# A change to a kernel

A Trainium2 kernel in Tile for eight cores. Each change is traced through the code before it is run; then its result is given, and at the end why.

## The inputs

From the reference program:

~~~python
kernel_name = 'mk_seq_postln_d1_jaxref_r8_0f6d5a'
~~~

The reference program's inputs, by name, type and shape, before any split over the cores:

~~~text
L0_attn_x: bfloat16 [2, 1024, 512]
L0_attn_Wq: bfloat16 [512, 512]
L0_attn_Wk: bfloat16 [512, 128]
L0_attn_Wv: bfloat16 [512, 128]
L0_attn_Wo: bfloat16 [512, 512]
L0_ffn_gate_w: bfloat16 [16, 512]
L0_ffn_w_gate_up: bfloat16 [16, 256, 512]
L0_ffn_w_down: bfloat16 [16, 512, 128]
L0_ffn_shared_w_gate_up: bfloat16 [1024, 512]
L0_ffn_shared_w_down: bfloat16 [512, 512]
~~~

## The kernel

This version passes the check below.

~~~python
import numpy as np
import ml_dtypes
from contextlib import ExitStack
import concourse.bass as bass
from concourse import mybir
BF = mybir.dt.bfloat16
F16 = mybir.dt.float16
F32 = mybir.dt.float32
ACTF = mybir.ActivationFunctionType
ALU = mybir.AluOpType
PSUM = bass.MemoryType.PSUM
ALL = ("core_a", "core_b", "hbm")
GROUPS = [list(range(8))]
S = 1024
D = 512
EPS = 1e-5
def input_shard_spec():
    return {
        "L0_attn_x": ("core_a", None, None),
        "L0_ffn_w_gate_up": (ALL, None, None),
        "L0_ffn_w_down": (ALL, None, None),
        "L0_ffn_shared_w_gate_up": (ALL, None),
        "L0_ffn_shared_w_down": (ALL, None),
    }
def _tables():
    inv = 1.0 / 10000.0 ** (np.arange(0, 16, 2, dtype=np.float64) / 16)
    ang = np.arange(S, dtype=np.float64)[None, :] * inv[:, None]
    cos, sin = np.cos(ang), np.sin(ang)
    tab = np.zeros((32, S), np.float64)
    for d in range(16):
        tab[d] = cos[d // 2]
        tab[16 + d] = sin[d // 2] * (1.0 if d % 2 == 0 else -1.0)
    tab = np.tile(tab, (4, 1)).astype(np.float16)
    p = np.arange(128)[:, None]
    i = np.arange(32)[None, :]
    per = []
    for c in range(4):
        mask = (p <= 4 * i + c).astype(ml_dtypes.bfloat16).view(np.float16)
        per.append(np.concatenate([tab[:, 256 * c : 256 * c + 256], tab[:, c::4], mask], 1))
    ident = np.eye(128)
    perm = np.zeros((128, 128))
    for j in range(4):
        for d in range(16):
            perm[32 * j + d, 32 * j + d] = 1
            perm[32 * j + 16 + (d ^ 1), 32 * j + d] = 1
            perm[32 * j + (d ^ 1), 32 * j + 16 + d] = 1
            perm[32 * j + 16 + d, 32 * j + 16 + d] = 1
    cst = np.concatenate([ident, perm], 1).astype(ml_dtypes.bfloat16)
    return np.ascontiguousarray(np.stack(per)), cst
def kernel(tc, ins, outs):
    nc = tc.nc
    x, Wq, Wk, Wv, Wo = (ins["L0_attn_" + n] for n in ("x", "Wq", "Wk", "Wv", "Wo"))
    gate_w, wgu, wd, sgu, sd = (
        ins["L0_ffn_" + n] for n in ("gate_w", "w_gate_up", "w_down", "shared_w_gate_up", "shared_w_down")
    )
    out = outs[0]
    per, cst = _tables()
    per_d = nc.inline_tensor(per, name="per_c")
    cst_d = nc.inline_tensor(cst, name="cst_c")
    pid = nc.partition_id()
    c = pid % 4
    ab = pid // 4
    with ExitStack() as st:
        const = st.enter_context(tc.tile_pool(name="const", bufs=1))
        work = st.enter_context(tc.tile_pool(name="work", bufs=2))
        early_cm = tc.tile_pool(name="early", bufs=1)
        early = early_cm.__enter__()
        misc = st.enter_context(tc.tile_pool(name="misc", bufs=2, space=PSUM))
        ybank = st.enter_context(tc.tile_pool(name="ybank", bufs=1, space=PSUM))
        start_cm = tc.tile_pool(name="start", bufs=5, space=PSUM, reuse_waits="tile")
        startp = start_cm.__enter__()
        st.enter_context(tc.manual_schedule(engines={mybir.EngineType.PE, mybir.EngineType.Pool}))
        def mt(shape, dt=F32):
            return misc.tile(shape, dt, tag="m", name="m")
        def ps_tile(shape, dt=F32):
            return startp.tile(shape, dt, tag="p", name="p")
        kg = [const.tile([128, 8, 256], F16, name=f"kg{G}") for G in range(2)]
        vg = const.tile([128, 8, 256], F16, name="vg")
        gs = const.tile([128, 8, 768], BF, name="gs")
        ge = [const.tile([128, 8, 1536], BF, name=f"ge{e}") for e in range(2)]
        every = [const.tile([128, 8, D], BF, name="ev0")] + [
            const.tile([128, 8, D // 2], BF, name=f"ev{h}") for h in (1, 2)
        ]
        shared = [kg[0], vg, kg[1], gs, *ge, *every]
        cc = st.enter_context(
            tc.collective(replica_groups=GROUPS, shared_outs=[t[:] for t in shared], sems=9)
        )
        def allgather(n, src):
            dst = shared[n]
            inc = cc.remote_dma_broadcast_einops(
                dst[:], src, remote_sem=cc.sems[n], repeat="R p f -> S p R f"
            )
            cc.wait_inc(cc.sems[n], inc, acquire=[dst[:]])
        cs = const.tile([128, 256], BF, name="cs")
        nc.scalar.dma_start(out=cs[:], in_=cst_d[:, :])
        ident, perm = cs[:, 0:128], cs[:, 128:256]
        wk = early.tile([128, 4, 128], BF, name="wk")
        nc.scalar.dma_start(out=wk[:], in_=Wk[:, :].rearrange("(k p) n -> p k n", p=128))
        xk = early.tile([128, 2, D], BF, name="xk")
        nc.sync.dma_start(
            out=xk[:], in_=x[0, :, :].rearrange("(c b p) h -> c p b h", c=4, p=128)[bass.ds(c, 1)].squeeze(0)
        )
        pc = const.tile([128, 544], F16, name="pc")
        nc.gpsimd.dma_start(out=pc[:], in_=per_d[:, :, :][bass.ds(c, 1)].squeeze(0))
        tk, tq, mk = pc[:, 0:256], pc[:, 256:512], pc[:, 512:544].bitcast(BF)
        xo = const.tile([128, 2, D], BF, name="xo")
        nc.gpsimd.dma_start(
            out=xo[:], in_=x[0, :, :].rearrange("(t p c) h -> c p t h", c=4, p=128)[bass.ds(c, 1)].squeeze(0)
        )
        wv = early.tile([128, 4, 128], BF, name="wv")
        nc.sync.dma_start(out=wv[:], in_=Wv[:, :].rearrange("(k p) n -> p k n", p=128))
        wq = early.tile([128, 4, 512], BF, name="wq")
        nc.sync.dma_start(out=wq[:], in_=Wq[:, :].rearrange("(k p) n -> p k n", p=128))
        sgu_n = early.tile([128, D], BF, name="sgu_n")
        nc.sync.dma_start(out=sgu_n[:], in_=sgu[:, :])
        sd_n = early.tile([64, D], BF, name="sd_n")
        nc.sync.dma_start(out=sd_n[:], in_=sd[:, :])
        gu_n = early.tile([128, 4, D], BF, name="gu_n")
        nc.sync.dma_start(out=gu_n[:], in_=wgu[:, :, :].rearrange("e (b p) h -> p (e b) h", p=128))
        wd_n = early.tile([128, 8, 128], BF, name="wd_n")
        nc.sync.dma_start(out=wd_n[:], in_=wd[:, :, :].rearrange("e (b p) i -> p (e b) i", p=128))
        gw_n = early.tile([16, D], BF, name="gw_n")
        nc.sync.dma_start(out=gw_n[:], in_=gate_w[:, :])
        wo = const.tile([128, 4, D], BF, name="wo")
        nc.sync.dma_start(out=wo[:], in_=Wo[:, :].rearrange("(k p) n -> p k n", p=128))
        zz = early.tile([128, 512], BF, name="zz")
        nc.vector.memset(zz[:], 0.0)
        pw = const.tile([128, 1], F32, name="pw")
        nc.gpsimd.memset(pw[:], -0.5)
        vaug = const.tile([128, 8, 8, 32], F16, name="vaug")
        nc.gpsimd.memset(vaug[:], 1.0)
        wps = ps_tile([128, 512])
        for _ in range(9):
            nc.tensor.matmul(wps[:], zz[:, 0:128], zz[:], start=True, stop=True)
        wkd = early.tile([128, 32, 2, 16], BF, name="wkd")
        wqd = early.tile([128, 32, 2, 16, 4], BF, name="wqd")
        wkd_v = wkd[:].rearrange("p (k G j) s d -> p k G (j s d)", k=4, G=2)
        wqd_v = wqd[:].rearrange("p (k G j) s d e -> p k G e (j s d)", k=4, G=2)
        for s_, eng in ((0, nc.vector.tensor_copy), (1, nc.scalar.copy)):
            eng(wkd[:, :, s_, :], wk[:].rearrange("p k (g d) -> p (k g) d", d=16))
        def xposes(dst, src):
            ps = ps_tile([128, 2, 4, 128], BF)
            for b in range(2):
                for k in range(4):
                    nc.tensor.transpose(ps[:, b, k, :], src[:, b, 128 * k : 128 * k + 128], ident)
            dv = dst[:].rearrange("p k (b t) -> p b k t", b=2)
            nc.vector.tensor_copy(dv[:, 0], ps[:, 0])
            nc.scalar.copy(dv[:, 1], ps[:, 1])
        xkT = early.tile([128, 4, 256], BF, name="xkT")
        xposes(xkT, xk)
        kab = early.tile([128, 2, 256], F16, name="kab")
        ps = ps_tile([128, 2, 256])
        for G in range(2):
            for k in range(4):
                nc.tensor.matmul(ps[:, G, :], wkd_v[:, k, G], xkT[:, k, :], start=k == 0, stop=k == 3)
        nc.vector.tensor_mul(kab[:], ps[:], tk.unsqueeze(1).to_broadcast([128, 2, 256]))
        psv = ps_tile([128, 2, 128])
        for b in range(2):
            for k in range(4):
                nc.tensor.matmul(
                    psv[:, b, :], xkT[:, k, 128 * b : 128 * b + 128], wv[:, k, :], start=k == 0, stop=k == 3
                )
        ps = ps_tile([128, 512])
        nc.tensor.matmul(ps[:], perm, kab[:].rearrange("p G t -> p (G t)"), start=True, stop=True)
        km = [early.tile([128, 256], F16, name=f"km{G}") for G in range(2)]
        vm = early.tile([128, 256], F16, name="vm")
        nc.vector.tensor_copy(km[0][:], ps[:, 0:256])
        nc.scalar.copy(vm[:], psv[:].rearrange("p b n -> p (b n)"))
        nc.scalar.copy(km[1][:], ps[:, 256:512])
        xoT = early.tile([128, 4, 256], BF, name="xoT")
        xposes(xoT, xo)
        wq_r = wq[:].rearrange("p k (g e d) -> p (k g) d e", e=4, d=16)
        nc.gpsimd.tensor_copy(wqd[:, :, 0, :, :], wq_r)
        nc.scalar.copy(wqd[:, :, 1, :, :], wq_r)
        allgather(0, km[0][:])
        allgather(1, vm[:])
        allgather(2, km[1][:])
        ms = early.tile([128, 768], BF, name="ms")
        ps = ps_tile([128, 768], BF)
        for k in range(4):
            nc.tensor.transpose(ps[:, 128 * k : 128 * k + 128], sgu_n[:, 128 * k : 128 * k + 128], ident)
        for s in range(4):
            nc.tensor.transpose(
                ps[:, 512 + 64 * s : 576 + 64 * s], sd_n[:, 128 * s : 128 * s + 128], ident[0:64, 0:64]
            )
        nc.vector.tensor_copy(ms[:], ps[:])
        allgather(3, ms[:])
        QT = const.tile([128, 2, 4, 256], F16, name="QT")
        for G in range(2):
            for e2 in range(2):
                ps = ps_tile([128, 2, 256])
                for e in range(2):
                    for k in range(4):
                        nc.tensor.matmul(
                            ps[:, e, :], wqd_v[:, k, G, 2 * e2 + e], xoT[:, k, :], start=k == 0, stop=k == 3
                        )
                nc.vector.tensor_mul(
                    QT[:, G, 2 * e2 : 2 * e2 + 2, :], ps[:], tq.unsqueeze(1).to_broadcast([128, 2, 256])
                )
        idf = const.tile([128, 128], F32, name="idf")
        nc.vector.tensor_copy(idf[:], ident)
        ident16 = const.tile([128, 128], F16, name="ident16")
        nc.vector.tensor_copy(ident16[:], ident)
        ident16 = ident16[:]
        KT = const.tile([128, 2, S], F16, name="KT")
        ktv = KT[:].rearrange("p G (r t) -> p G r t", r=4)
        for G in range(2):
            kgb = kg[G][:].rearrange("p (a r) f -> p a r f", a=2)[:, bass.ds(ab, 1)].squeeze(1)
            nc.vector.tensor_copy(ktv[:, G], kgb)
        vgb = vg[:].rearrange("p (a r) f -> p a r f", a=2)[:, bass.ds(ab, 1)].squeeze(1)
        vgb = vgb.rearrange("p r (b g d) -> p (r b) g d", b=2, g=8)
        nc.vector.tensor_copy(vaug[:, :, :, 0:16], vgb)
        me = [early.tile([128, 1536], BF, name=f"me{e}") for e in range(2)]
        gT = const.tile([128, 4, 16], F32, name="gT")
        def expert_chunks():
            for e in range(2):
                ps = mt([128, 4, 2, 128], BF)
                for k in range(4):
                    for b in range(2):
                        nc.tensor.transpose(ps[:, k, b, :], gu_n[:, 2 * e + b, 128 * k : 128 * k + 128], ident)
                    if k == 1:
                        yield
                nc.vector.tensor_copy(me[e][:, 0:1024], ps[:].rearrange("p k b i -> p (k b i)"))
                yield
                ps = mt([128, 512], BF)
                for b in range(4):
                    nc.tensor.transpose(ps[:, 128 * b : 128 * b + 128], wd_n[:, 4 * e + b, :], ident)
                nc.vector.tensor_copy(me[e][:, 1024:1536], ps[:])
                allgather(4 + e, me[e][:])
                yield
            ps = mt([128, 4, 16], BF)
            for k in range(4):
                nc.tensor.transpose(ps[:, k, :], gw_n[:, 128 * k : 128 * k + 128], ident[0:16, 0:16])
            nc.vector.tensor_copy(gT[:], ps[:])
            yield
        sgu_g = gs[:, :, 0:512].rearrange("p r (k i) -> p r k i", k=4)
        sd_g = gs[:, :, 512:768].rearrange("p r (s h) -> p s r h", s=4)
        gu_g = [g[:, :, 0:1024].rearrange("p r (k i) -> p r k i", k=4) for g in ge]
        wd_g = [g[:, :, 1024:1536] for g in ge]
        start_cm.__exit__(None, None, None)
        def units(half):
            nkb = 4 if half == 0 else 8
            return [(half, G, kb) for G in range(2) for kb in range(nkb)]
        class Attn:
            def __init__(self, spool, pvpool):
                self.spool, self.pvpool = spool, pvpool
                self.pts = {}
            def geom(self, u):
                half, G, kb = u
                off = max(0, 32 * kb - 128 * half)
                return half, G, kb, off, 128 - off, 32 * kb >= 128 * half
            def scores(self, u, jp):
                half, G, kb, off, n, diag = self.geom(u)
                sp = self.spool.tile([128, 2, 512], F32, name="sp")
                spv = sp[:, :, 0 : 4 * n].rearrange("p a (e n) -> p a e n", e=4)
                for a in range(2):
                    j = 2 * jp + a
                    nc.tensor.matmul(
                        spv[:, a],
                        KT[32 * j : 32 * j + 32, G, 128 * kb : 128 * kb + 128],
                        QT[32 * j : 32 * j + 32, G, :, 128 * half + off : 128 * half + 128],
                        start=True,
                        stop=True,
                    )
                pt = work.tile([128, 2, 4, n], BF, name="pt", tag="pt", bufs=6, padded_shape=[128, 2, 4, 128])
                nc.scalar.activation(pt[:], spv, ACTF.Exp, scale=0.25)
                if diag:
                    nc.vector.tensor_mul(
                        pt[:, :, :, 0:32],
                        pt[:, :, :, 0:32],
                        mk.unsqueeze(1).unsqueeze(1).to_broadcast([128, 2, 4, 32]),
                    )
                self.pts[u, jp] = pt
            def values(self, u):
                half, G, kb, off, n, diag = self.geom(u)
                last = kb == (3 if half == 0 else 7)
                if kb == 0:
                    self.pv = self.pvpool.tile([128, 4, 128], F32, name="pv")
                for j in range(4):
                    nc.tensor.matmul(
                        self.pv[32 * j : 32 * j + 32, :, off:128],
                        vaug[:, kb, 4 * G + j, :],
                        self.pts[u, j // 2][:, j % 2],
                        start=kb == 0,
                        stop=last,
                    )
                if last:
                    ou = work.tile([128, 4, 128], F32, name="ou")
                    nc.vector.tensor_copy(ou[:], self.pv[:])
                    return ou
        def layernorm(dst, src, lo=0, hi=None):
            stt = work.tile([128, 6], F32, name="stt")
            nc.vector.bn_stats(stt[:], src)
            mv = work.tile([128, 2], F32, name="mv")
            nc.vector.bn_aggr(mv[:], stt[:])
            rstd = work.tile([128, 1], F32, name="rstd")
            nc.gpsimd.tensor_scalar_add(rstd[:], mv[:, 1:2], EPS)
            nc.gpsimd.tensor_tensor(rstd[:], rstd[:], pw[:], ALU.pow)
            for d, s in zip(dst, [src] if len(dst) == 1 else [src[:, 0:256], src[:, 256:512]]):
                nc.vector.tensor_scalar(d, s, mv[:, 0:1], rstd[:], ALU.subtract, ALU.mult)
        class Post:
            def __init__(self, half, alloc):
                self.half, self.alloc = half, alloc
                self.on = work.tile([128, 2, 4, 4, 16], F16, name="on")
            def norm(self, G, ou):
                ps = self.alloc([128, 4, 128], F32)
                for e in range(4):
                    nc.tensor.transpose(ps[:, e, :], ou[:, e, :], idf[:])
                pv = ps[:].rearrange("p e (j s) -> p j e s", j=4)
                rs = work.tile([128, 4, 4], F32, name="rs")
                nc.vector.reciprocal(rs[:], pv[:, :, :, 16])
                nc.vector.tensor_mul(
                    self.on[:, G], pv[:, :, :, 0:16], rs[:].unsqueeze(3).to_broadcast([128, 4, 4, 16])
                )
            def flip(self):
                of = self.on[:].rearrange("p G j e d -> p (G j e d)")
                ps = self.alloc([128, 4, 128], F16)
                idh = ident16
                for k in range(4):
                    nc.tensor.transpose(ps[:, k, :], of[:, 128 * k : 128 * k + 128], idh)
                oT = work.tile([128, 4, 128], F16, name="oT")
                nc.vector.tensor_copy(oT[:], ps[:])
                self.oT = oT
            def proj(self):
                ps = self.alloc([128, 512], F32)
                for k in range(4):
                    nc.tensor.matmul(ps[:], self.oT[:, k, :], wo[:, k, :], start=k == 0, stop=k == 3)
                r = work.tile([128, 512], F32, name="r", tag="r")
                nc.vector.tensor_add(r[:], ps[:], xo[:, self.half, :])
                self.x1 = work.tile([128, 512], F32, name="x1")
                layernorm([self.x1[:]], r[:])
            def xT(self):
                ps = self.alloc([128, 4, 128], F32)
                for k in range(4):
                    nc.tensor.transpose(ps[:, k, :], self.x1[:, 128 * k : 128 * k + 128], idf[:])
                self.x1T = work.tile([128, 4, 128], F16, name="x1T")
                x1Tf = self.x1Tf = work.tile([128, 4, 128], F32, name="x1Tf", bufs=1)
                nc.vector.tensor_copy(x1Tf[:], ps[:])
                nc.vector.tensor_copy(self.x1T[:], x1Tf[:])
            def route(self):
                lg = self.alloc([128, 16], F32)
                for k in range(4):
                    nc.tensor.matmul(lg[:], self.x1Tf[:, k, :], gT[:, k, :], start=k == 0, stop=k == 3)
                l = work.tile([128, 16], F32, name="l")
                nc.vector.tensor_copy(l[:], lg[:])
                m8 = work.tile([128, 8], F32, name="m8")
                nc.vector.max(m8[:], l[:])
                nm = work.tile([128, 1], F32, name="nm")
                nc.vector.tensor_scalar_mul(nm[:], m8[:, 0:1], -1.0)
                p = work.tile([128, 16], F32, name="p")
                nc.scalar.activation(p[:], l[:], ACTF.Exp, bias=nm[:])
                pm = work.tile([128, 16], F32, name="pm")
                den = work.tile([128, 1], F32, name="den")
                nc.vector.scalar_tensor_tensor(
                    pm[:], l[:], m8[:, 1:2], p[:], ALU.is_ge, ALU.mult, accum_out=den[:]
                )
                rd = work.tile([128, 1], F32, name="rd")
                nc.vector.reciprocal(rd[:], den[:])
                self.cb = work.tile([128, 16], BF, name="cb")
                nc.vector.tensor_scalar(self.cb[:], pm[:], rd[:], 0.5, ALU.mult, ALU.mult)
            def cT(self):
                ps = self.alloc([16, 128], BF)
                nc.tensor.transpose(ps[:], self.cb[:], ident)
                self.cbT = work.tile([16, 128], BF, name="cbT")
                nc.vector.tensor_copy(self.cbT[:], ps[:])
                self.cw = work.tile([128, 2, 8, 128], BF, name="cw")
            def cwb(self, q):
                ps = self.alloc([128, 4, 128], F32)
                for i in range(4):
                    e = 2 * (4 * (q % 2) + i) + q // 2
                    nc.tensor.matmul(ps[:, i, :], ident[0:16, e : e + 1].to_broadcast([16, 128]), self.cbT[:], start=True, stop=True)
                nc.vector.tensor_copy(self.cw[:, q // 2, 4 * (q % 2) : 4 * (q % 2) + 4, :], ps[:])
        class Ffn:
            def __init__(self, post, gpool, ypool):
                self.post, self.gpool, self.ypool = post, gpool, ypool
                self.gu = []
            def gate_up(self, batch, which, q):
                if q == 0:
                    self.gu = self.gu[:which] + [self.gpool()]
                dst = self.gu[which]
                for k in range(4):
                    if batch == 0:
                        lw = sgu_g[:, 4 * which + q, k, :]
                    else:
                        lw = gu_g[(batch - 1) // 2][:, 4 * ((batch - 1) % 2) + q, k, 128 * which : 128 * which + 128]
                    nc.tensor.matmul(
                        dst[:, 128 * q : 128 * q + 128], lw, self.post.x1T[:, k, :], start=k == 0, stop=k == 3
                    )
                if q < 3:
                    return
                if which == 0:
                    th = work.tile([128, 512], BF, name="th")
                    nc.scalar.activation(th[:], dst, ACTF.Tanh, scale=0.5)
                    self.s2 = work.tile([128, 512], BF, name="s2")
                    nc.vector.scalar_tensor_tensor(self.s2[:], th[:], 1.0, dst, ALU.add, ALU.mult)
                    return
                a = work.tile([128, 4, 128], BF, name="a")
                af = a[:].rearrange("p e t -> p (e t)")
                if batch == 0:
                    nc.vector.scalar_tensor_tensor(af, self.s2[:], 0.5, dst, ALU.mult, ALU.mult)
                else:
                    s3 = work.tile([128, 512], BF, name="s3")
                    nc.vector.tensor_mul(s3[:], self.s2[:], dst)
                    b = batch - 1
                    cwv = self.post.cw[:, b // 2, 4 * (b % 2) : 4 * (b % 2) + 4, :]
                    nc.vector.tensor_mul(af, s3[:], cwv.rearrange("p e t -> p (e t)"))
                self.a = a
            def down(self, batch, q, a):
                if batch == 0:
                    if q == 0:
                        self.y = self.ypool()
                    rhs = sd_g[:, q]
                else:
                    b = batch - 1
                    rhs = wd_g[b // 2][:, 4 * (b % 2) + q, :]
                nc.tensor.matmul(
                    self.y, a[:, q, :], rhs, start=batch == 0 and q == 0, stop=batch == 4 and q == 3
                )
            def chunks(self, p):
                side = [p.route, None, None, p.cT, None] + [lambda q=q: p.cwb(q) for q in range(4)]
                prev = None
                for batch in range(6):
                    ch = []
                    if batch < 5:
                        ch += [("g", batch, w, q) for w in range(2) for q in range(4)]
                    if prev is not None:
                        pa = prev
                        dn = [("d", batch - 1, q, pa) for q in range(4)]
                        ch = ch[0:4] + dn + ch[4:] if batch < 5 else dn
                    for i, t in enumerate(ch):
                        if t[0] == "g":
                            self.gate_up(*t[1:])
                        else:
                            self.down(*t[1:])
                        if side and i != 7 and not (t[0] == "g" and i < 3):
                            f = side.pop(0)
                            if f:
                                f()
                        yield
                    prev = self.a
            def finish(self, pieces):
                r2 = work.tile([128, 512], F32, name="r2", tag="r")
                nc.vector.tensor_add(r2[:], self.y, self.post.x1[:])
                fin = work.tile([128, 512], BF, name="fin")
                w = 512 // len(pieces)
                parts = [fin[:, w * i : w * i + w] for i in range(len(pieces))]
                layernorm(parts, r2[:])
                half = self.post.half
                for i, (n, part) in enumerate(zip(pieces, parts)):
                    allgather(n, part)
                for i, n in enumerate(pieces):
                    for b in range(2):
                        nc.sync.dma_start(
                            out=out[b, 512 * half : 512 * half + 512, w * i : w * i + w].rearrange(
                                "(p c) h -> p c h", c=4
                            ),
                            in_=shared[n][:, 4 * b : 4 * b + 4, :],
                        )
        def take(gen, n):
            for _ in range(n):
                if next(gen, "end") == "end":
                    return False
            return True
        post = [Post(0, mt), Post(1, None)]
        def ytile():
            return ybank.tile([128, 512], F32, tag="y", name="y")[:]
        fA = Ffn(post[0], lambda: mt([128, 512])[:], ytile)
        ous = []
        def filler_a():
            p = post[0]
            for st_ in (lambda: p.norm(0, ous[0]), lambda: p.norm(1, ous[1]), None, p.flip, p.proj, None, None, None, p.xT):
                if st_:
                    st_()
                yield
            yield from fA.chunks(p)
        seq = units(0) + units(1)
        n_a = len(units(0))
        ex = expert_chunks()
        fill = filler_a()
        with tc.tile_pool(name="spool", bufs=2, space=PSUM, reuse_waits="tile") as spool, tc.tile_pool(
            name="pvpool", bufs=1, space=PSUM, reuse_waits="tile"
        ) as pvpool:
            at = Attn(spool, pvpool)
            at.scores(seq[0], 0)
            at.scores(seq[0], 1)
            at.scores(seq[1], 0)
            for i, u in enumerate(seq):
                if i + 1 < len(seq):
                    at.scores(seq[i + 1], 1)
                ou = at.values(u)
                if ou is not None:
                    ous.append(ou)
                if i + 2 < len(seq):
                    at.scores(seq[i + 2], 0)
                if i < n_a - 1:
                    take(ex, 2)
                else:
                    take(fill, 2)
        with tc.tile_pool(name="xpool", bufs=5, space=PSUM, reuse_waits="tile") as xpool:
            def xt(shape, dt=F32):
                return xpool.tile(shape, dt, tag="x", name="x")
            p = post[1]
            p.alloc = xt
            p.norm(0, ous[2])
            p.norm(1, ous[3])
            take(fill, 4)
            p.flip()
            take(fill, 2)
            p.proj()
            take(fill, 12)
            p.xT()
            take(fill, 6)
            fB = Ffn(p, lambda: xt([128, 512])[:], ytile)
            while take(fill, 1):
                pass
            fA.finish([6])
            for _ in fB.chunks(p):
                pass
            fB.finish([7, 8])
        early_cm.__exit__(None, None, None)
~~~

## The check

Each version is built for the chip and then run in the instruction-level simulator with its race detector on. The run must end, and the outputs must be finite and agree with the reference within bounds. A version can fail by a data race, a semaphore race, a deadlock, NaN or inf, wrong values, a read of memory that it has not written, or a refusal by the build. The simulator fills memory that was never written with NaN and refuses most reads of bytes that still belong to an earlier tile. Tile gives a tile its slot at its first write; tiles of one tag take their slots in the order in which the code first writes them, while other ready work may be reordered; a deadlock over slots is found when the kernel is built. The race detector takes semaphore waits and drains, with what follows from them, as order. Queue order serves between TensorE's matmuls and transposes, except in the row-tile case below; on another engine it does not order a compute instruction's write after an earlier compute instruction's read, whatever the distance. It also counts as data races, when nothing orders them, two engines on one PSUM bank and 32-partition quadrant, reads included; two matmuls from different row tiles of one tiling mode into one bank and quadrant; and two Pool instructions in which different Q7 cores both read or both write the same 16 partitions, the cores being counted from each operand's start partition. A wait on an engine's compute instruction covers its earlier compute instructions. Most reads of SBUF or PSUM bytes last written under another tensor's name are refused, padding included.

## Change 1, to the kernel above

~~~diff
--- before.py
+++ after.py
@@ -6,6 +6,7 @@
 BF = mybir.dt.bfloat16
 F16 = mybir.dt.float16
 F32 = mybir.dt.float32
+E = mybir.EngineType
 ACTF = mybir.ActivationFunctionType
 ALU = mybir.AluOpType
 PSUM = bass.MemoryType.PSUM
@@ -69,7 +70,7 @@
         ybank = st.enter_context(tc.tile_pool(name="ybank", bufs=1, space=PSUM))
         start_cm = tc.tile_pool(name="start", bufs=5, space=PSUM, reuse_waits="tile")
         startp = start_cm.__enter__()
-        st.enter_context(tc.manual_schedule(engines={mybir.EngineType.PE, mybir.EngineType.Pool}))
+        st.enter_context(tc.manual_schedule(engines={E.PE, E.Pool, E.DVE, E.Activation}))
         def mt(shape, dt=F32):
             return misc.tile(shape, dt, tag="m", name="m")
         def ps_tile(shape, dt=F32):
@@ -100,17 +101,17 @@
         nc.sync.dma_start(
             out=xk[:], in_=x[0, :, :].rearrange("(c b p) h -> c p b h", c=4, p=128)[bass.ds(c, 1)].squeeze(0)
         )
+        wv = early.tile([128, 4, 128], BF, name="wv")
+        nc.sync.dma_start(out=wv[:], in_=Wv[:, :].rearrange("(k p) n -> p k n", p=128))
         pc = const.tile([128, 544], F16, name="pc")
-        nc.gpsimd.dma_start(out=pc[:], in_=per_d[:, :, :][bass.ds(c, 1)].squeeze(0))
+        nc.sync.dma_start(out=pc[:], in_=per_d[:, :, :][bass.ds(c, 1)].squeeze(0))
         tk, tq, mk = pc[:, 0:256], pc[:, 256:512], pc[:, 512:544].bitcast(BF)
+        wq = early.tile([128, 4, 512], BF, name="wq")
+        nc.sync.dma_start(out=wq[:], in_=Wq[:, :].rearrange("(k p) n -> p k n", p=128))
         xo = const.tile([128, 2, D], BF, name="xo")
-        nc.gpsimd.dma_start(
+        nc.sync.dma_start(
             out=xo[:], in_=x[0, :, :].rearrange("(t p c) h -> c p t h", c=4, p=128)[bass.ds(c, 1)].squeeze(0)
         )
-        wv = early.tile([128, 4, 128], BF, name="wv")
-        nc.sync.dma_start(out=wv[:], in_=Wv[:, :].rearrange("(k p) n -> p k n", p=128))
-        wq = early.tile([128, 4, 512], BF, name="wq")
-        nc.sync.dma_start(out=wq[:], in_=Wq[:, :].rearrange("(k p) n -> p k n", p=128))
         sgu_n = early.tile([128, D], BF, name="sgu_n")
         nc.sync.dma_start(out=sgu_n[:], in_=sgu[:, :])
         sd_n = early.tile([64, D], BF, name="sd_n")
@@ -138,43 +139,65 @@
         wqd_v = wqd[:].rearrange("p (k G j) s d e -> p k G e (j s d)", k=4, G=2)
         for s_, eng in ((0, nc.vector.tensor_copy), (1, nc.scalar.copy)):
             eng(wkd[:, :, s_, :], wk[:].rearrange("p k (g d) -> p (k g) d", d=16))
+        wqd_g = wqd[:].rearrange("p (k G j) s d e -> p G s k j d e", k=4, G=2)
+        wq_g = wq[:].rearrange("p k (G j e d) -> p G k j d e", G=2, j=4, e=4)
+        def dup_q(eng, G, s_):
+            for k in range(4):
+                eng(wqd_g[:, G, s_, k], wq_g[:, G, k])
         def xposes(dst, src):
-            ps = ps_tile([128, 2, 4, 128], BF)
-            for b in range(2):
-                for k in range(4):
-                    nc.tensor.transpose(ps[:, b, k, :], src[:, b, 128 * k : 128 * k + 128], ident)
-            dv = dst[:].rearrange("p k (b t) -> p b k t", b=2)
-            nc.vector.tensor_copy(dv[:, 0], ps[:, 0])
-            nc.scalar.copy(dv[:, 1], ps[:, 1])
+            for b, eng in ((0, nc.vector.tensor_copy), (1, nc.scalar.copy)):
+                ps = ps_tile([128, 4, 128], BF)
+                for k in range(4):
+                    nc.tensor.transpose(ps[:, k, :], src[:, b, 128 * k : 128 * k + 128], ident)
+                eng(dst[:, :, 128 * b : 128 * b + 128], ps[:])
         xkT = early.tile([128, 4, 256], BF, name="xkT")
         xposes(xkT, xk)
         kab = early.tile([128, 2, 256], F16, name="kab")
-        ps = ps_tile([128, 2, 256])
         for G in range(2):
+            ps = ps_tile([128, 256])
             for k in range(4):
-                nc.tensor.matmul(ps[:, G, :], wkd_v[:, k, G], xkT[:, k, :], start=k == 0, stop=k == 3)
-        nc.vector.tensor_mul(kab[:], ps[:], tk.unsqueeze(1).to_broadcast([128, 2, 256]))
+                nc.tensor.matmul(ps[:], wkd_v[:, k, G], xkT[:, k, :], start=k == 0, stop=k == 3)
+            nc.vector.tensor_mul(kab[:, G], ps[:], tk)
         psv = ps_tile([128, 2, 128])
         for b in range(2):
             for k in range(4):
                 nc.tensor.matmul(
                     psv[:, b, :], xkT[:, k, 128 * b : 128 * b + 128], wv[:, k, :], start=k == 0, stop=k == 3
                 )
-        ps = ps_tile([128, 512])
-        nc.tensor.matmul(ps[:], perm, kab[:].rearrange("p G t -> p (G t)"), start=True, stop=True)
         km = [early.tile([128, 256], F16, name=f"km{G}") for G in range(2)]
         vm = early.tile([128, 256], F16, name="vm")
-        nc.vector.tensor_copy(km[0][:], ps[:, 0:256])
-        nc.scalar.copy(vm[:], psv[:].rearrange("p b n -> p (b n)"))
-        nc.scalar.copy(km[1][:], ps[:, 256:512])
-        xoT = early.tile([128, 4, 256], BF, name="xoT")
-        xposes(xoT, xo)
-        wq_r = wq[:].rearrange("p k (g e d) -> p (k g) d e", e=4, d=16)
-        nc.gpsimd.tensor_copy(wqd[:, :, 0, :, :], wq_r)
-        nc.scalar.copy(wqd[:, :, 1, :, :], wq_r)
+        for G, eng in ((0, nc.vector.tensor_copy), (1, nc.scalar.copy)):
+            ps = ps_tile([128, 256])
+            nc.tensor.matmul(ps[:], perm, kab[:, G], start=True, stop=True)
+            if G == 1:
+                nc.scalar.copy(vm[:], psv[:].rearrange("p b n -> p (b n)"))
+            eng(km[G][:], ps[:])
         allgather(0, km[0][:])
         allgather(1, vm[:])
         allgather(2, km[1][:])
+        dup_q(nc.vector.tensor_copy, 0, 0)
+        dup_q(nc.scalar.copy, 0, 1)
+        xoT = early.tile([128, 4, 256], BF, name="xoT")
+        xposes(xoT, xo)
+        dup_q(nc.gpsimd.tensor_copy, 1, 0)
+        dup_q(nc.scalar.copy, 1, 1)
+        QT = const.tile([128, 2, 4, 256], F16, name="QT")
+        def q_chunks(G, alloc):
+            for e2 in range(2):
+                ps = alloc([128, 2, 256])
+                for e in range(2):
+                    for k in range(4):
+                        nc.tensor.matmul(
+                            ps[:, e, :], wqd_v[:, k, G, 2 * e2 + e], xoT[:, k, :], start=k == 0, stop=k == 3
+                        )
+                    if e == 0:
+                        yield
+                nc.vector.tensor_mul(
+                    QT[:, G, 2 * e2 : 2 * e2 + 2, :], ps[:], tq.unsqueeze(1).to_broadcast([128, 2, 256])
+                )
+                yield
+        for _ in q_chunks(0, ps_tile):
+            pass
         ms = early.tile([128, 768], BF, name="ms")
         ps = ps_tile([128, 768], BF)
         for k in range(4):
@@ -183,36 +206,24 @@
             nc.tensor.transpose(
                 ps[:, 512 + 64 * s : 576 + 64 * s], sd_n[:, 128 * s : 128 * s + 128], ident[0:64, 0:64]
             )
-        nc.vector.tensor_copy(ms[:], ps[:])
+        nc.scalar.copy(ms[:], ps[:])
         allgather(3, ms[:])
-        QT = const.tile([128, 2, 4, 256], F16, name="QT")
-        for G in range(2):
-            for e2 in range(2):
-                ps = ps_tile([128, 2, 256])
-                for e in range(2):
-                    for k in range(4):
-                        nc.tensor.matmul(
-                            ps[:, e, :], wqd_v[:, k, G, 2 * e2 + e], xoT[:, k, :], start=k == 0, stop=k == 3
-                        )
-                nc.vector.tensor_mul(
-                    QT[:, G, 2 * e2 : 2 * e2 + 2, :], ps[:], tq.unsqueeze(1).to_broadcast([128, 2, 256])
-                )
-        idf = const.tile([128, 128], F32, name="idf")
-        nc.vector.tensor_copy(idf[:], ident)
-        ident16 = const.tile([128, 128], F16, name="ident16")
-        nc.vector.tensor_copy(ident16[:], ident)
-        ident16 = ident16[:]
         KT = const.tile([128, 2, S], F16, name="KT")
         ktv = KT[:].rearrange("p G (r t) -> p G r t", r=4)
-        for G in range(2):
+        def keys(G):
             kgb = kg[G][:].rearrange("p (a r) f -> p a r f", a=2)[:, bass.ds(ab, 1)].squeeze(1)
             nc.vector.tensor_copy(ktv[:, G], kgb)
+        keys(0)
         vgb = vg[:].rearrange("p (a r) f -> p a r f", a=2)[:, bass.ds(ab, 1)].squeeze(1)
         vgb = vgb.rearrange("p r (b g d) -> p (r b) g d", b=2, g=8)
         nc.vector.tensor_copy(vaug[:, :, :, 0:16], vgb)
+        idf = const.tile([128, 128], F32, name="idf")
+        ident16 = const.tile([128, 128], F16, name="ident16")
         me = [early.tile([128, 1536], BF, name=f"me{e}") for e in range(2)]
         gT = const.tile([128, 4, 16], F32, name="gT")
         def expert_chunks():
+            yield from q_chunks(1, mt)
+            keys(1)
             for e in range(2):
                 ps = mt([128, 4, 2, 128], BF)
                 for k in range(4):
@@ -232,6 +243,8 @@
             for k in range(4):
                 nc.tensor.transpose(ps[:, k, :], gw_n[:, 128 * k : 128 * k + 128], ident[0:16, 0:16])
             nc.vector.tensor_copy(gT[:], ps[:])
+            nc.vector.tensor_copy(idf[:], ident)
+            nc.vector.tensor_copy(ident16[:], ident)
             yield
         sgu_g = gs[:, :, 0:512].rearrange("p r (k i) -> p r k i", k=4)
         sd_g = gs[:, :, 512:768].rearrange("p r (s h) -> p s r h", s=4)
@@ -264,16 +277,18 @@
                     )
                 pt = work.tile([128, 2, 4, n], BF, name="pt", tag="pt", bufs=6, padded_shape=[128, 2, 4, 128])
                 nc.scalar.activation(pt[:], spv, ACTF.Exp, scale=0.25)
-                if diag:
-                    nc.vector.tensor_mul(
-                        pt[:, :, :, 0:32],
-                        pt[:, :, :, 0:32],
-                        mk.unsqueeze(1).unsqueeze(1).to_broadcast([128, 2, 4, 32]),
-                    )
                 self.pts[u, jp] = pt
             def values(self, u):
                 half, G, kb, off, n, diag = self.geom(u)
                 last = kb == (3 if half == 0 else 7)
+                if diag:
+                    for jp in range(2):
+                        pt = self.pts[u, jp]
+                        nc.vector.tensor_mul(
+                            pt[:, :, :, 0:32],
+                            pt[:, :, :, 0:32],
+                            mk.unsqueeze(1).unsqueeze(1).to_broadcast([128, 2, 4, 32]),
+                        )
                 if kb == 0:
                     self.pv = self.pvpool.tile([128, 4, 128], F32, name="pv")
                 for j in range(4):
@@ -296,8 +311,10 @@
             rstd = work.tile([128, 1], F32, name="rstd")
             nc.gpsimd.tensor_scalar_add(rstd[:], mv[:, 1:2], EPS)
             nc.gpsimd.tensor_tensor(rstd[:], rstd[:], pw[:], ALU.pow)
-            for d, s in zip(dst, [src] if len(dst) == 1 else [src[:, 0:256], src[:, 256:512]]):
-                nc.vector.tensor_scalar(d, s, mv[:, 0:1], rstd[:], ALU.subtract, ALU.mult)
+            def apply():
+                for d, s in zip(dst, [src] if len(dst) == 1 else [src[:, 0:256], src[:, 256:512]]):
+                    nc.vector.tensor_scalar(d, s, mv[:, 0:1], rstd[:], ALU.subtract, ALU.mult)
+            return apply
         class Post:
             def __init__(self, half, alloc):
                 self.half, self.alloc = half, alloc
@@ -315,7 +332,7 @@
             def flip(self):
                 of = self.on[:].rearrange("p G j e d -> p (G j e d)")
                 ps = self.alloc([128, 4, 128], F16)
-                idh = ident16
+                idh = ident16[:]
                 for k in range(4):
                     nc.tensor.transpose(ps[:, k, :], of[:, 128 * k : 128 * k + 128], idh)
                 oT = work.tile([128, 4, 128], F16, name="oT")
@@ -328,8 +345,9 @@
                 r = work.tile([128, 512], F32, name="r", tag="r")
                 nc.vector.tensor_add(r[:], ps[:], xo[:, self.half, :])
                 self.x1 = work.tile([128, 512], F32, name="x1")
-                layernorm([self.x1[:]], r[:])
+                self.ln = layernorm([self.x1[:]], r[:])
             def xT(self):
+                self.ln()
                 ps = self.alloc([128, 4, 128], F32)
                 for k in range(4):
                     nc.tensor.transpose(ps[:, k, :], self.x1[:, 128 * k : 128 * k + 128], idf[:])
@@ -349,6 +367,9 @@
                 nc.vector.tensor_scalar_mul(nm[:], m8[:, 0:1], -1.0)
                 p = work.tile([128, 16], F32, name="p")
                 nc.scalar.activation(p[:], l[:], ACTF.Exp, bias=nm[:])
+                self.rt = l, m8, p
+            def route2(self):
+                l, m8, p = self.rt
                 pm = work.tile([128, 16], F32, name="pm")
                 den = work.tile([128, 1], F32, name="den")
                 nc.vector.scalar_tensor_tensor(
@@ -386,13 +407,15 @@
                     nc.tensor.matmul(
                         dst[:, 128 * q : 128 * q + 128], lw, self.post.x1T[:, k, :], start=k == 0, stop=k == 3
                     )
+                if which == 1 and q == 1:
+                    self.s2 = work.tile([128, 512], BF, name="s2")
+                    nc.vector.scalar_tensor_tensor(self.s2[:], self.th[:], 1.0, self.gu[0], ALU.add, ALU.mult)
                 if q < 3:
                     return
                 if which == 0:
                     th = work.tile([128, 512], BF, name="th")
                     nc.scalar.activation(th[:], dst, ACTF.Tanh, scale=0.5)
-                    self.s2 = work.tile([128, 512], BF, name="s2")
-                    nc.vector.scalar_tensor_tensor(self.s2[:], th[:], 1.0, dst, ALU.add, ALU.mult)
+                    self.th = th
                     return
                 a = work.tile([128, 4, 128], BF, name="a")
                 af = a[:].rearrange("p e t -> p (e t)")
@@ -417,7 +440,7 @@
                     self.y, a[:, q, :], rhs, start=batch == 0 and q == 0, stop=batch == 4 and q == 3
                 )
             def chunks(self, p):
-                side = [p.route, None, None, p.cT, None] + [lambda q=q: p.cwb(q) for q in range(4)]
+                side = [p.route, None, p.route2, p.cT, None] + [lambda q=q: p.cwb(q) for q in range(4)]
                 prev = None
                 for batch in range(6):
                     ch = []
@@ -432,7 +455,7 @@
                             self.gate_up(*t[1:])
                         else:
                             self.down(*t[1:])
-                        if side and i != 7 and not (t[0] == "g" and i < 3):
+                        if side and (batch, i) > (0, 0) and i < (8, 4, 0)[min(batch, 2)]:
                             f = side.pop(0)
                             if f:
                                 f()
@@ -444,7 +467,7 @@
                 fin = work.tile([128, 512], BF, name="fin")
                 w = 512 // len(pieces)
                 parts = [fin[:, w * i : w * i + w] for i in range(len(pieces))]
-                layernorm(parts, r2[:])
+                layernorm(parts, r2[:])()
                 half = self.post.half
                 for i, (n, part) in enumerate(zip(pieces, parts)):
                     allgather(n, part)
@@ -461,6 +484,8 @@
                 if next(gen, "end") == "end":
                     return False
             return True
+        def yalloc(shape, dt=F32):
+            return ybank.tile(shape, dt, tag="y", name="y")
         post = [Post(0, mt), Post(1, None)]
         def ytile():
             return ybank.tile([128, 512], F32, tag="y", name="y")[:]
@@ -472,6 +497,7 @@
                 if st_:
                     st_()
                 yield
+            p.alloc = yalloc
             yield from fA.chunks(p)
         seq = units(0) + units(1)
         n_a = len(units(0))
~~~

### Trace

1. Hunks in order.
 - `E` alias, and `manual_schedule` widened from PE and Pool to PE, Pool, DVE and Activation.
 - Input loads: `pc`, `xo` move from `nc.gpsimd` to `nc.sync`; `wv`, `wq` reordered.
 - `dup_q` fills `wqd` by G, s and k; `xposes` uses one `p` tile per b; `kab`, `perm` matmul and `km` split by G.
 - `q_chunks(G, alloc)` writes `QT`: G=0 on the `start` pool, G=1 later on `misc` through `mt`.
 - `ms` copy moves to Scalar; `keys(G)` writes `KT[:, G]`: 0 at once, 1 inside `expert_chunks`. `idf`, `ident16` are written at the end of `expert_chunks`.
 - Mask multiply moves from `scores` to `values`; `layernorm` returns `apply`; `route` is split; `s2` is delayed to `which == 1 and q == 1`.
 - The `side` condition changes; `p.alloc = yalloc` puts the route, cT and cwb tiles on tag `y`, one slot.

2. Schedule hunk. With four engines in code order, a slot deadlock needs a tile's new write to stand in the code before an accessor of that slot's previous tile. This is tested below for the `start` pool and the tags `pt`, `y` and `m`. The in-order DVE queue also has `keys(0)` waiting on the gather of `km[0]`. `allgather(0..2)` all stand earlier in the code and depend only on earlier copies, so no core withholds what another waits for.

3. Loads. Plain copies without a cast, `per_d` F16 to `pc` F16 and `x` to BF `xo` like `xk`. The Trainium skill's DMA page allows plain loads from SP; casts or accumulates require GpSimd. Legal.

4. `dup_q`. `wqd_g[:, G, s_, k]` has shape [128, j=4, d=16, e=4], and `wq_g[:, G, k]` the same. Column 512 = G·256 + j·64 + e·16 + d, matching the old `(g e d)` with g = 4G + j. The (G, s) pairs written are (0,0), (0,1), (1,0), (1,1), so `wqd` is complete before any `q_chunks`. Operands are SBUF only, so the Pool copy is legal.

5. `start` pool, five slots. Tiles in order: `wps` 0, `xposes` 1 and 2, key products 3 and 4, `psv` 0, perm G=0 in 1, perm G=1 in 2. `psv` is read by the `vm` copy, which precedes the later `xoT` tiles in 3 and 4 and the Q tile that comes to 0. Every reader stands before the reuse. Each tile is at most 2 KiB. No cycle.

6. `QT` and `KT` for G=1 are now produced inside a generator that is advanced during attention. The question is whether each is written before the first `scores` with G=1. `seq = units(0) + units(1)`; `units(0)` is G=0, kb 0..3 at indices 0..3, then G=1, kb 0..3 at 4..7. So `seq[4]` = (0, 1, 0) is the first G=1 unit.

7. Count the advances of `ex`. Before the loop, `scores` runs for seq[0] twice and seq[1] once, with no `take`.
 - i=0: `scores(seq[1], 1)`, `values(seq[0])`, `scores(seq[2], 0)`, then `take(ex, 2)`: nexts 1 and 2.
 - i=1: ends with `scores(seq[3], 0)`, then nexts 3 and 4.
 - i=2: `scores(seq[3], 1)`, `values(seq[2])`, `scores(seq[4], 0)`, and only then nexts 5 and 6.

8. Contents of each next. `q_chunks(1, mt)` yields after e=0 and after the multiply, for e2=0 and e2=1: four yields. Next 2 writes `QT[:, 1, 0:2]` and next 4 writes `QT[:, 1, 2:4]`. So `QT` for G=1 is complete in time. The generator is then suspended at its last `yield`, still inside `yield from q_chunks(1, mt)`. Only next 5 lets it return and reach `keys(1)`.

9. So `scores(seq[4], 0)` in i=2 comes in the code before `keys(1)`. Its matmuls take `KT[32 * j : 32 * j + 32, G, 128 * kb : 128 * kb + 128]` with G=1, kb=0, j=0 and 1. Who else writes `KT[:, 1]`? `KT` is a `const` tile made just above `keys`; `keys(0)` writes `ktv[:, 0]` only, and no other line writes the tile. Those 128 columns on partitions 0..63 have no writer before the read.

10. Could the schedule mend it? Dependencies follow the code order, so the later `keys(1)` write is a write after a read: it waits for the matmul rather than feeding it. PE and DVE are also held to code order. The read therefore comes first on every schedule and every core. `scores(seq[4], 1)` runs at i=3, after next 5, so only the jp=0 half is affected. The bytes are fresh `const` memory with NaN fill; left to run, Exp would carry NaN into `pt` and `pv`.

11. Remaining places. `idf` and `ident16` are written in next 11 (4 from Q, 6 from experts, 1 from the gate), at i=5; the first reader `norm(0)` is at i=7. Closed by `take(ex, 2)` for i<7, 14 nexts in all.

12. Masks in `values`: the multiply on `pts[u, jp]` precedes that unit's matmuls. Live `pt` tiles peak at five, against `bufs=6`. `spool` takes four banks, `pvpool` one, `misc` two, `ybank` one: eight.

13. Tag `y`. Batch 0 pops at i=1..7: route, None, route2, cT, None, cwb0, cwb1; batch 1 pops cwb2, cwb3 at i=0, 1. `self.y` is first written at batch 1, i=4, after each of these tiles' reader. The multiply for batch 1 needs `cw` from cwb0, already done. No slot cycle.

14. Tag `m` in fA: gate and up tiles alternate over two slots; the gate tile's last reader is `s2` at which=1, q=1, before the next batch's gate tile. The delayed `self.ln()` precedes the transposes of `x1` in `xT`. Both are sound.

15. Weighing. The slot pools and the reordered post-processing hold. The one fault is certain: the first G=1 score matmul reads `KT[:, 1]` before any instruction has written it. The expected report is a read of never-written memory; the same fault named by its NaN would be the alternative label.

Verdict before the run: it reads memory that it has not written, or goes out of bounds (chance of passing: 4 in 100).

### Result

The version read memory that it had not written, or went out of bounds.

~~~text
concourse.bass_interp.WorkerFailure: Worker process crashed during simulation: 1 (exit code 1), 2 (exit code 1), 3 (exit code 1), 4 (exit code 1), 5 (exit code 1), 6 (exit code 1), 7 (exit code 1), 8 (exit code 1)
Worker 1 raised RuntimeError: Attempt to read data for sbuf tensor KT_293 (id: 41) accessed memory that's uninitialized
(The other workers' errors are in this exception's `raised`, and on stderr.)
~~~

## Trying a fix

Step 9 of the trace found this fault. The uninitialized sbuf tensor `KT_293` that worker 1 reports is the `KT` of that step, read by `scores(seq[4], 0)` before `keys(1)`. A repair has to place `keys(1)` within the first four nexts of `ex`.

~~~diff
--- before.py
+++ after.py
@@ -223,6 +223,6 @@
         gT = const.tile([128, 4, 16], F32, name="gT")
         def expert_chunks():
+            keys(1)
             yield from q_chunks(1, mt)
-            keys(1)
             for e in range(2):
                 ps = mt([128, 4, 2, 128], BF)
~~~

Next 1, at i=0, now writes `KT[:, 1]`, and next 4, at i=1, completes `QT[:, 1]`; both precede the first G=1 scores at i=2. The yields keep their count. The DVE queue now waits earlier for the gather of `km[1]`, but every core sends it earlier in code order, so no cycle appears. The remaining risk is a second fault in the later attention or feed-forward code that the stopped run never reached. Chance of passing: 88 in 100.

The patched version passed the check.

The run confirms the cure: `keys(1)` now comes before its first reader. The patched version was not run on a chip. The patch gives up letting the G=1 query multiplies run ahead of that copy's wait for the gather. "A repair has to place `keys(1)` within the first four nexts" is too strong: moving `take(ex, 2)` ahead of `at.scores(seq[i + 2], 0)` would also put it before the read. No run tested the other hunks alone.

## Why change 1 failed

The rule is that code order fixes which write feeds a read: a write placed later waits for the read instead of supplying it. Before the change, the plain loop `for G in range(2)` filled both halves of `KT` ahead of all attention code, so every score found its keys written.

A chip would be harmed too (not run): by the code order, `scores(seq[4], 0)` would use whatever bytes SBUF held instead of the keys, because `keys(1)` stands after it.

The trace in hindsight. Steps 6 to 9 decided it: they set the index of the first G=1 unit against the count of advances.

Step 12 is false where it says "Live `pt` tiles peak at five". At most four are live: just before `values(u)`, two of u and two of the next unit. After it, two remain and one is added. `bufs=6` still covers this.

The first run settles the label that step 15 left open: the report is uninitialized memory, not NaN. The patched version passed, so no second fault showed behind the first.

To carry over. When a producer is moved into a generator advanced a few steps per loop trip, count the advances up to its line and compare with the first consumer in code order, including consumers issued two units ahead and before that trip's advance.
